# A change to a kernel

A Trainium2 kernel in raw Bass. Each change is traced through the code before it is run; then its result is given, and at the end why.

## The inputs

From the reference program:

~~~python
kernel_name = 'mk_flamingo_gated_d4_seqx_r8_6d53f1'
~~~

The reference program's inputs, by name, type and shape:

~~~text
x: float32 [16, 256, 128]
ctx_1024: float32 [16, 64, 128]
mask_Bx1xSxS2_ik1: int32 [16, 1, 256, 64]
g_xattn: float32 [4]
g_ffn: float32 [4]
L0_xattn_WQ: float32 [16, 128, 64]
L0_xattn_WK: float32 [16, 128, 64]
L0_xattn_WV: float32 [16, 128, 64]
L0_xattn_WO: float32 [1024, 128]
L0_ffn_weight: float32 [128, 128]
L0_ffn_bias: float32 [128]
L0_ffn_delta_w: float32 [128, 4]
L0_ffn_delta_act: float32 [1]
L1_xattn_Wv: float32 [8, 8]
L1_xattn_Wk: float32 [8, 8]
L1_xattn_Wq: float32 [8, 8]
L1_ffn_proj: float32 [128, 16]
L1_ffn_C1: float32 [16, 64]
L1_ffn_Win1: float32 [129, 64]
L1_ffn_Wout1: float32 [512, 64]
L1_ffn_C2: float32 [16, 64]
L1_ffn_Win2: float32 [513, 64]
L1_ffn_Wout2: float32 [128, 64]
L2_xattn_w_sim: float32 [384]
L2_xattn_b_sim: float32 [1]
L2_xattn_W_qv: float32 [512, 128]
L2_xattn_b_qv: float32 [128]
L2_ffn_input_ids: int32 [2, 64]
L2_ffn_gate_w: float32 [16, 128]
L2_ffn_gate_b: float32 [16]
L2_ffn_w13: float32 [16, 128, 128]
L2_ffn_w2: float32 [16, 128, 64]
L2_ffn_w13_s: float32 [128, 128]
L2_ffn_w2_s: float32 [128, 64]
L3_xattn_Wq: float32 [128, 128]
L3_xattn_bq: float32 [128]
L3_xattn_Wk: float32 [128, 128]
L3_xattn_bk: float32 [128]
L3_xattn_Wv: float32 [128, 128]
L3_xattn_bv: float32 [128]
L3_xattn_Wp: float32 [128, 128]
L3_xattn_bp: float32 [128]
L3_ffn_Wg: float32 [128, 8]
L3_ffn_W_in: float32 [8, 128, 512]
L3_ffn_W_out: float32 [8, 256, 128]
~~~

## The kernel

This version passes the check below. Parts that the changes do not touch are left out, as marked.

~~~python
import concourse.bass as bass
from concourse import mybir
from contextlib import ExitStack
class Steps:
    def __init__(self, eng, sem):
        self.eng, self.sem, self.n, self.base = eng, sem, 0, 0
    def __call__(self, ins):
        ins.then_inc(self.sem, 1)
        self.n += 1
        self.eng.wait_ge(self.sem, self.base + self.n)
    def loop(self, start, end, per, body):
        before = self.n
# ... lines 13 to 17 left out
def flamingo_stack(nc, A, out):
    f32, bf16, i32, u32 = mybir.dt.float32, mybir.dt.bfloat16, mybir.dt.int32, mybir.dt.uint32
    ALU, ACT, AX = mybir.AluOpType, mybir.ActivationFunctionType, mybir.AxisListType
    MUL, ADD, SUB, MAX, MIN = ALU.mult, ALU.add, ALU.subtract, ALU.max, ALU.min
    ds = bass.ds
    B, S, D, T = 16, 256, 128, 64
    NT = B * S // 128
    H, HD = 16, D // 16
    TPG = 4
    NG = NT // TPG
    BPG = TPG * 128 // S
    GW = TPG * 128
    HT = H * T
    LN_EPS = 1e-5
# ... lines 32 to 38 left out
    with ctx:
# ... lines 40 to 47 left out
        stats = sb("stats", [128, NT, 6])
        mean, rstd = sb("mean", [128, NT]), sb("rstd", [128, NT])
        lnt = sb("lnt", [128, 4, NT])
        ctxT = sb("ctxT", [128, B * T])
        big_a, big_b = sb("big_a", [128, B * HT]), sb("big_b", [128, B * HT])
        att = sb("att", [128, 4 * HT])
        probs = att[:, 0:2 * HT].rearrange("p (j n) -> p j n", j=2)
        probsT = att[:, 2 * HT:4 * HT].rearrange("p (j n) -> p j n", j=2)
        vals = sb("vals", [128, 8, 128])
        xn = sb("xn", [128, 2, TPG, D])
        xnT = sb("xnT", [128, 2, GW])
# ... lines 59 to 64 left out
        ident = sb("ident", [128, 128])
# ... lines 66 to 74 left out
        ones = sb("ones", [1, 128])
        warm = sb("warm", [1, 8])
        rows = sb("rows", [1, 4, D])
        wblk = sb("wblk", [128, 3, D])
# ... lines 79 to 88 left out
        psum = ctx.enter_context(nc.psum_tensor("bank", [128, 8 * 512], f32))
        bank = [psum[:, 512 * i:512 * (i + 1)] for i in range(8)]
# ... lines 91 to 93 left out
        dve_step, pool_step = sem("dve_step"), sem("pool_step")
# ... lines 95 to 97 left out
        g_built, stats_ready = sem("g_built"), sem("stats_ready")
        biased = sem("biased")
        layer_done = sem("layer_done")
        class Att:
            def __init__(self):
                self.xn, self.xT, self.xT_evac = sem("att_xn"), sem("att_xT"), sem("att_xT_evac")
# ... lines 104 to 107 left out
                self.o, self.o_read, self.normed = sem("att_o"), sem("att_o_read"), sem("att_normed")
        class Narrow:
            def __init__(self):
                self.xn, self.xT, self.xT_evac = sem("n_xn"), sem("n_xT"), sem("n_xT_evac")
# ... lines 112 to 119 left out
        class Front:
            def __init__(self):
                self.xn, self.xT, self.xT_evac = sem("front_xn"), sem("front_xT"), sem("front_xT_evac")
                self.lg, self.lg_evac = sem("front_lg"), sem("front_lg_evac")
        att_sems, narrow = Att(), Narrow()
# ... lines 125 to 197 left out
        NC2, LAG = NE2 // 2 + 1, 4
# ... lines 199 to 215 left out
        idx2, slots3 = scratch(big_b, 3328, 128, TOP3, NT), scratch(big_b, 3392, 128, TOP3, NT).bitcast(i32)
# ... lines 217 to 221 left out
        token, slot_no = scratch(big_b, 3712, 128, NT).bitcast(i32), scratch(big_b, 3744, 128, ST3).bitcast(i32)
        slot_f, numbers3 = scratch(big_b, 3754, 128, ST3), scratch(big_b, 3764, 128, NE3, ST3).bitcast(i32)
        second, gate3 = scratch(big_b, 3844, 128, NE3, ST3), scratch(big_b, 3924, 128, TOP3, NT)
        deviation, var3, tmp3 = (lnt[:, k] for k in range(3))
        pr, small3 = scratch(att, 0, 128, NT, NE3 + TOP3), scratch(att, 384, 128, 8, TOP3, NT)
        limits = scratch(att, 896, 128, NE3, NT)
        slot_var, slot_root, slot_tmp, slot_shift = (scratch(att, 1920 + 80 * k, 128, NE3, ST3) for k in range(4))
# ... lines 229 to 235 stand in the diff
        zs, dz, ztmp, s1, s2, et1, et2, scan0 = (scratch(big_a, 512 * k, 128, NT, E1) for k in range(8))
        small = scratch(big_a, 4096, 128, 8, NT)
        a4, aT = scratch(big_a, 4352, 128, TPG, 128), scratch(big_a, 4864, 48, GW)
        g1s, g2s, z1s, z2s = (scratch(big_a, 5376 + 512 * k, 128, GW) for k in range(4))
# ... lines 240 to 246 left out
        g1, g3 = (store[:, 0:B * HT // 2].rearrange("p (b n) -> p b n", b=B) for store in (big_b, big_a))
        @block.sync
        def _(sp):
            for dst, src in ((wkT, "wkT0"), (wqT, "wqT0")):
                sp.dma_start(dst, A[src]).then_inc(dma_wqk, 16)
            for dst, src in ((wvT, "wvT0"), (wo, "wo0")):
                sp.dma_start(dst, A[src]).then_inc(dma_wvo, 16)
            sp.dma_start(ctxT[:, :], A["ctxT"]).then_inc(dma_ctx, 16)
            for dst, src in ((head_of, "head_of"), (tg, "gates"), (ident, "ident"), (identb, "identb"), (tri, "tri"),
                             (onesb, "onesb")):
                sp.dma_start(dst[:, :], A[src]).then_inc(dma_const, 16)
            for half in range(2):
                sp.dma_start(causal[T * half:T * half + T, :], A["causal"]).then_inc(dma_const, 16)
                sp.dma_start(negI[64 * half:64 * half + 64, :], A["negI"][:, 0:HT // 2]).then_inc(dma_const, 16)
            for r in range(4):
                for part in range(2):
                    at = 32 * r + 8 * part
                    sp.dma_start(spread8[at:at + 8, :], A["spread3"][0:8, 0:HT // 2]).then_inc(dma_const, 16)
# ... lines 265 to 267 left out
            sp.dma_start(wblk[:, :, :], A["blk1"]).then_inc(dma_blk, 16)
            for k, (dst, src) in enumerate(((deltas, "deltas"), (kconst, "kconst"), (rows, "rows"), (colb, "colb"),
                                            (gateb, "gateb"), (vbias3, "vbias3"), (wq0, "wq0"), (wp3, "wp3"))):
                sp.dma_start(dst[:], A[src]).then_inc(dma_late, 16)
            sp.wait_ge(fold_used, 1)
            for dst, src in early:
                sp.dma_start(dst, src).then_inc(dma_w[0], 16)
# ... lines 275 to 278 left out
            sp.dma_start(outs3.rearrange("(p r) d -> p r d", p=128),
                         blank[:, 0, 0:D].unsqueeze(1).broadcast_to([128, TOP3 * NT, D])).then_inc(dma_fill, 16)
            sp.wait_ge(layer_done, 1)
# ... lines 282 to 285 left out
            sp.wait_ge(layer_done, 3)
            for dst, src in ((w_in3, "w_in3"), (w_out3, "w_out3")):
                sp.dma_start(dst, A[src]).then_inc(dma_w[2], 16)
            sp.dma_start(wblk[:, :, :], A["blk3"]).then_inc(dma_blk, 16)
            for g in range(NG):
                sp.wait_ge(e.cT_evac, g + 1)
                sp.dma_start(gates2[g].rearrange("e (t p) -> (e t) p", p=128), cT).then_inc(dma_gates, 16)
                if g > 1:
                    sp.wait_ge(e.act, (NC2 - 1) * (g - 1))
# ... lines 295 to 321 left out
        def _(pe):
# ... lines 323 to 339 left out
            def attention0(s, G):
                def to_features(b):
                    pe.wait_ge(s.xn, b + 1)
                    if b:
                        pe.wait_ge(s.xT_evac, b)
                    for j in range(2):
                        mm = nc.tensor.transpose(bank[6][:, j * 128:(j + 1) * 128], xn[:, 0, j], ident[:, :])
                    mm.then_inc(s.xT, 1)
                def score(b, j, h):
                    pe.wait_ge(s.xT_evac, b + 1)
# ... lines 350 to 360 left out
                def maxima_transpose(b):
                    pe.wait_ge(s.xT_evac, min(b + 2, B))
                    pe.wait_ge(s.nmax, b + 1)
                    nc.tensor.transpose(bank[6][:, S:S + 64].bitcast(bf16), msplit[:, 0], identb[:, :]).then_inc(s.nmT, 1)
# ... lines 365 to 371 left out
                def values(b):
                    for r in (1, 0):
                        if b and r == 0:
                            pe.wait_ge(s.o_read, 2 * b)
# ... lines 376 to 398 left out
                for b in range(B):
# ... lines 400 to 409 left out
                    if b + 2 < B:
                        to_features(b + 2)
# ... lines 412 to 419 left out
                        maxima_transpose(b + 1)
                    pe.wait_ge(s.pT_evac, 4 * b + 3)
                    weighted(1, 0)
                    if b + 1 < B:
# ... lines 424 to 430 stand in the diff
                def to_features(b):
                    pe.wait_ge(s.xn, t0 + b + 1)
                    if b and not wide:
                        pe.wait_ge(s.xT_evac, t0 + b)
                    if b and wide:
# ... lines 436 to 447 stand in the diff
                        pe.wait_ge(s.free, 2 * t0 + 2 * b + j)
                    if b and j == 0 and wide:
                        pe.wait_ge(s.nmT_evac, t0 + b)
                        pe.wait_ge(s.v_evac, t0 + b)
                    if wide and b > 2 and j == 0:
                        pe.wait_ge(s.p_read, b - 2)
                    for g in range(2):
                        rows_g = slice(64 * g, 64 * g + 64)
                        mm = nc.tensor.matmul(bank[4 + g], feat(b)[rows_g, j * 128:(j + 1) * 128], G[rows_g, b, :],
                                              start=True, stop=wide)
                    if not wide:
                        for g in range(2):
                            rows_g = slice(64 * g, 64 * g + 64)
# ... lines 461 to 479 left out
                def maxima_transposes(b):
                    pe.wait_ge(s.split, t0 + b + 1)
                    if not wide:
                        pe.wait_ge(s.xT_evac, min(b + 2, B))
# ... lines 484 to 514 left out
                def output_tokens(b):
                    pe.wait_ge(s.o_evac, t0 + b + 1)
                    for j in range(2):
                        for c in range(2):
                            dst = bank[7][:, j * S:(j + 1) * S].rearrange("p (i c e) -> p i c e", i=4, c=2)[:, :, c]
# ... lines 520 to 531 left out
                def projection(b):
                    for j in range(2):
                        dst = bank[5][:, 128 + j * 128:128 + (j + 1) * 128]
# ... lines 535 to 569 left out
                def last_logits():
                    pe.wait_ge(front_sems.xT_evac, F3S["xT_evac"] + 1)
                    logits(xnT[:, 0, 0:S], bank[2][:, 0:16])
                def layer1():
# ... lines 574 to 579 left out
                    for b in range(B):
# ... lines 581 to 586 left out
                        if b + 2 < B:
                            to_features(b + 2)
                        if b + 1 < B:
                            values(b + 1)
                            natural(b + 1, 1)
                        weighted(b)
                        if b + 1 < B:
# ... lines 594 to 605 stand in the diff
                    for b in range(B):
                        if b:
                            output_tokens(b - 1)
                        if b + 2 < B:
                            to_features(b + 2)
# ... lines 611 to 613 left out
                        if b + 2 < B:
                            queries(b + 2)
# ... lines 616 to 637 left out
            def layer1_keys():
                pe.wait_ge(weights_ready, 1)
                for n in range(4):
# ... lines 641 to 643 left out
                    nc.tensor.matmul(bank[n][:, :], wblk[:, n // 2], src, start=True, stop=True).then_inc(keys_mm, 1)
            def similarity_tables():
# ... lines 646 to 650 left out
                for n in range(4):
                    dst = bank[(5, 6, 7, 3)[n]]
# ... lines 653 to 661 left out
            def quantised_ffn():
                pe.wait_ge(weights_ready, 2)
                nc.tensor.transpose(bank[2][:, 0:128], wq0[:, :], ident[:, :]).then_inc(kernel0_mm, 1)
# ... lines 665 to 670 left out
                def turn(g, first=False, last=False):
# ... lines 672 to 674 left out
                    for j in range(TPG):
                        dst = bank[1][:, j * 128:(j + 1) * 128]
# ... lines 677 to 687 left out
            def mumoe():
# ... lines 689 to 693 left out
                def features(g):
                    if g in (0, 1, 2):
                        pe.wait_ge(front_sems.xn, g + 1)
                    else:
                        pe.wait_ge(r_xn, g - 2)
                    if g > 1:
                        pe.wait_ge(front_sems.xT_evac, g - 1)
# ... lines 701 to 704 left out
                def logits(g):
                    pe.wait_ge(front_sems.xT_evac, g + 1)
# ... lines 707 to 784 left out
            def similarity_attention():
                pe.wait_ge(m.g2, 3)
                def features(g):
                    pe.wait_ge(m.xn, g + 1)
# ... lines 789 to 791 left out
                def similarities(g):
                    pe.wait_ge(m.xT_evac, g + 1)
# ... lines 794 to 821 left out
                def pooled_transpose(g):
                    pe.wait_ge(m.row, g + 1)
                    nc.tensor.transpose(bank[6][:, 8:10], hrow, ident[0:2, 0:2]).then_inc(m.hcT, 1)
# ... lines 825 to 835 left out
                def outputs_attended(g):
                    pe.wait_ge(m.prod, g + 1)
                    if g:
                        pe.wait_ge(m.o_read, g)
# ... lines 840 to 878 left out
            def experts2():
                def features(g):
                    pe.wait_ge(front_sems.xn, F2S["xn"] + g + 1)
# ... lines 882 to 886 left out
                def logits(g):
                    pe.wait_ge(front_sems.xT_evac, F2S["xT_evac"] + g + 1)
# ... lines 889 to 893 left out
                def gate_transpose(g):
                    pe.wait_ge(e.routed, g + 1)
                    nc.tensor.transpose(bank[7][0:64, 0:128], comb2.rearrange("p e t -> p (e t)"), ident[:, :]).then_inc(e.cT, 1)
                def up(n):
                    g, c = divmod(n, NC2)
                    if n > 2:
                        pe.wait_ge(e.used, n - 2)
# ... lines 901 to 904 left out
                def down(n):
                    g, c = divmod(n, NC2)
                    w = 128 if c < NC2 - 1 else F2
                    if c < NC2 - 1:
                        pe.wait_ge(e.act, (NC2 - 1) * g + c + 1)
                    else:
                        pe.wait_ge(e.used, n + 1)
                    if c == 0 and g:
                        pe.wait_ge(e.o_read, g)
                    for j in range(TPG):
                        mm = nc.tensor.matmul(bank[6][:, j * 128:(j + 1) * 128], act2[0:w, n % LAG, j * 128:(j + 1) * 128],
                                              w2T[0:w, c], start=(c == 0 and j == 0), stop=(c == NC2 - 1 and j == TPG - 1))
                    mm.then_inc(e.down, 1)
                features(0)
                logits(0)
                for n in range(NC2 * NG):
                    g, c = divmod(n, NC2)
# ... lines 922 to 924 left out
                    if g + 1 < NG:
                        if c == (4 if g == 0 else 0):
                            features(g + 1)
                        if c == (6 if g == 0 else 2):
                            logits(g + 1)
                        if c == (8 if g == 0 else 6):
# ... lines 931 to 938 stand in the diff
                    ex, i, n = chunks[q]
                    pe.wait_ge(k3.normed, q + 1)
                    if q:
                        pe.wait_ge(m.xT_evac, T3 + q)
                    for j in range(n):
                        mm = nc.tensor.transpose(bank[0][:, j * 128:(j + 1) * 128], xs[:, ex, i + j, 0:D], ident[:, :])
                    mm.then_inc(m.xT, 1)
                def up(q):
                    ex, i, n = chunks[q]
                    pe.wait_ge(m.xT_evac, T3 + q + 1)
# ... lines 949 to 958 left out
                def down(q):
                    ex, i, n = chunks[q]
                    pe.wait_ge(e.act, e3["act"] + 2 * q + 2)
                    if q:
                        pe.wait_ge(e.o_read, e3["o_read"] + q)
                    for j in range(n):
                        for f in range(2):
                            mm = nc.tensor.matmul(bank[7][:, j * 128:(j + 1) * 128], hf[:, q % 2, f, j * 128:(j + 1) * 128],
                                                  w_out3[:, 2 * ex + f], start=f == 0, stop=f == 1)
                    mm.then_inc(e.o, 1)
# ... lines 969 to 983 left out
            pe.wait_ge(layer_done, 1)
            quantised_ffn()
            pe.wait_ge(layer_done, 2)
            pe.wait_ge(g_built, B)
            pe.wait_ge(pool_set, 2)
            narrow_attention(1, narrow, g1)
            pe.wait_ge(layer_done, 3)
            mumoe()
            pe.wait_ge(layer_done, 4)
            pe.wait_ge(dma_w[1], 3 * 16)
            similarity_attention()
            pe.wait_ge(layer_done, 5)
# ... lines 996 to 1005 stand in the diff
        def _(act):
            def fold_weights():
                for n in range(0, 8, 2):
                    act.wait_ge(kernel0_mm, n + 1)
                    act.wait_ge(kernel0_evac, n)
                    src = bank[n][:, :]
                    if n < 4:
                        nc.scalar.copy(wqkT[:, 4 * n:4 * n + 4], src.rearrange("p (h d) -> p h d", h=4)).then_inc(kernel0_evac, 1)
                    else:
                        m = 2 * (n - 4)
                        for par in range(2):
                            cp = nc.scalar.copy(wvo[:, par, m:m + 2],
# ... lines 1018 to 1025 left out
            def attention0(s):
                scale = 64 ** -0.5
                def norms(b):
# ... lines 1029 to 1034 left out
                    ins.then_inc(s.xn, 1)
                def feature_evac(b):
                    act.wait_ge(s.xT, b + 1)
                    nc.scalar.copy(xnT[:, 0, 0:S], bank[6][:, 0:S]).then_inc(s.xT_evac, 1)
                def maxima_evac(b):
                    act.wait_ge(s.nmT, b + 1)
                    nc.scalar.copy(msplitT[:, 0:128], bank[6][:, S:S + 64].bitcast(bf16)).then_inc(s.nmT_evac, 1)
                def exponentials(b):
                    act.wait_ge(s.shifted, b + 1)
                    for j in range(2):
                        for h in range(2):
                            nc.scalar.activation(probs[:, j, h * 512:(h + 1) * 512], bank[2 * j + h][:, :],
                                                 ACT.Exp, scale=scale).then_inc(s.exp, 1)
# ... lines 1048 to 1059 left out
                for b in range(B):
                    exponentials(b)
                    for n, r in enumerate((1, 0)):
                        act.wait_ge(s.v, 2 * b + n + 1)
                        nc.scalar.copy(vals[:, 4 * r:4 * r + 4], bank[4 + r][:, :].rearrange("p (c d) -> p c d", c=4)) \
# ... lines 1065 to 1071 left out
                    turned_evac(b, 2)
                    if b + 1 < B:
                        maxima_evac(b + 1)
                    turned_evac(b, 3)
            def narrow_attention(L, s, scale):
# ... lines 1077 to 1086 stand in the diff
                    nmT = bank[4][:, 0:128] if wide else bank[6][:, S:S + 128]
                    nc.scalar.copy(msplitT[:, :], nmT.bitcast(bf16)).then_inc(s.nmT_evac, 1)
                def exponentials(b):
                    act.wait_ge(s.shifted, t0 + b + 1)
                    for half in range(2):
                        nc.scalar.activation(pT[:, 2 * half:2 * half + 2].rearrange("p i c s -> p (i c s)"),
                                             psum[:, 1024 * half:1024 * (half + 1)], ACT.Exp, scale=scale).then_inc(s.exp, 1)
                def output_evac(b):
                    act.wait_ge(s.o, t0 + b + 1)
                    nc.scalar.copy(oF.rearrange("p c s -> p (c s)"), bank[7]).then_inc(s.o_evac, 1)
                def turned_evac(b):
                    act.wait_ge(s.yT, b + 1)
                    if b:
                        nc.scalar.copy(xnT[:, :, S:2 * S], bank[6].rearrange("p (n s) -> p n s", n=2)).then_inc(s.yT_evac, 1)
                    else:
                        nc.scalar.copy(xnT[:, 1, S:2 * S], bank[6][:, S:2 * S]).then_inc(s.yT_evac, 1)
                def last_features():
                    act.wait_ge(front_sems.xT, F3S["xT"] + 1)
                    nc.scalar.copy(xnT[:, 0, 0:S], bank[0][:, 0:S]).then_inc(front_sems.xT_evac, 1)
# ... lines 1106 to 1113 stand in the diff
                        feature_evac(b + 2)
                    output_evac(b)
                    if wide and b + 2 < B:
                        query_evac(b + 2)
                    if wide and b:
# ... lines 1119 to 1121 left out
                if wide:
# ... lines 1123 to 1125 left out
                    nc.scalar.activation(pr, pr, ACT.Exp).then_inc(k3.softmax, 1)
# ... lines 1127 to 1131 left out
            def exp2_deltas():
                nc.scalar.activation(deltas[:, :], deltas[:, :], ACT.Tanh, scale=4.0).then_inc(tables_done, 1)
                act.wait_ge(tables_done, 2)
                nc.scalar.activation(deltas[:, :], deltas[:, :], ACT.Exp, scale=0.5 * 0.6931471805599453).then_inc(tables_done, 1)
# ... lines 1136 to 1144 left out
            def quantised_ffn():
                act.wait_ge(kernel0_mm, 8 + 2 * H + 1)
                nc.scalar.copy(wq0T[:, :], bank[2][:, 0:128]).then_inc(kernel0_evac, 1)
                similarity_tables()
                with act.Fori(0, NG) as g:
                    act.wait_ge(q_xT, g + 1)
                    nc.scalar.copy(xnT[:, 0], bank[0][:, :]).then_inc(q_xT_evac, 1)
            def mumoe():
                def gate_evac(g):
                    act.wait_ge(r_aT, g + 1)
                    nc.scalar.copy(aT, bank[0][0:48, :]).then_inc(r_aT_evac, 1)
                def rank_gates(g, k):
                    act.wait_ge(r_g, g + 1)
                    nc.scalar.copy((g1s, g2s)[k], bank[1 + k][:, :]).then_inc(r_g_evac, 1)
                def feature_evac(g):
                    act.wait_ge(front_sems.xT, g + 1)
                    nc.scalar.copy(xnT_all[:, g * GW:(g + 1) * GW], bank[4 + g % 2 if g < NG - 1 else 7][:, :]) \
                        .then_inc(front_sems.xT_evac, 1)
# ... lines 1163 to 1205 left out
            def similarity_attention():
                def feature_evac(g):
                    act.wait_ge(m.xT, g + 1)
                    nc.scalar.copy(xnT[:, g % 2], bank[0][:, :]).then_inc(m.xT_evac, 1)
                feature_evac(0)
                for g in range(NG):
                    act.wait_ge(m.sub, g + 1)
                    nc.scalar.activation(p4, p4, ACT.Exp).then_inc(m.exp, 1)
# ... lines 1214 to 1217 left out
                    nc.scalar.copy(p4T, bank[2][0:T, :]).then_inc(m.pT_evac, 1)
                    if g + 1 < NG:
                        feature_evac(g + 1)
            def experts2():
                def features(g):
                    act.wait_ge(front_sems.xT, F2S["xT"] + g + 1)
                    nc.scalar.copy(xnT_all[:, g * GW:(g + 1) * GW], bank[7][:, :]).then_inc(front_sems.xT_evac, 1)
                def scores(g):
                    act.wait_ge(front_sems.lg, F2S["lg"] + g + 1)
                    nc.scalar.activation(lg[:, TPG * g:TPG * g + TPG, :], bank[7][:, 0:TPG * NE2].rearrange(
                        "p (j e) -> p j e", j=TPG), ACT.Sigmoid).then_inc(front_sems.lg_evac, 1)
                def gate_evac(g):
                    act.wait_ge(e.cT, g + 1)
                    if g:
                        act.wait_ge(dma_gates, 16 * g)
                    nc.scalar.copy(cT, bank[7][0:64, 0:128]).then_inc(e.cT_evac, 1)
                features(0)
                scores(0)
                for n in range(NC2 * NG):
                    g, c = divmod(n, NC2)
                    w = 128 if c < NC2 - 1 else F2
                    act.wait_ge(e.h, n + 1)
                    if n > 2:
                        act.wait_ge(e.used, n - 2)
                    nc.scalar.activation(sg[0:w, n % 3], bank[2 * (n % 3)][0:w, :], ACT.Silu).then_inc(e.nonlinear, 1)
                    if n == 0:
                        gate_evac(0)
                    if g + 1 < NG:
                        if c == (4 if g == 0 else 0):
                            features(g + 1)
                        if c == (6 if g == 0 else 2):
                            scores(g + 1)
                        if c == (8 if g == 0 else 6):
                            gate_evac(g + 1)
            def experts3():
# ... lines 1253 to 1260 left out
                def features(q):
# ... lines 1262 to 1265 left out
                    nc.scalar.copy(xsT[:, q % 2, 0:w], bank[0][:, 0:w]).then_inc(m.xT_evac, 1)
# ... lines 1267 to 1294 left out
            def ln_roots(n):
                if n > 0:
                    nc.scalar.activation(warm[:, n:n + 1], ones[0:1, 0:1], ACT.Sqrt)
                act.wait_ge(ln_var, n + 1)
                nc.scalar.activation(rstd[:, :], lnt[:, 3], ACT.Sqrt).then_inc(ln_root, 1)
# ... lines 1300 to 1308 left out
            act.wait_ge(layer_done, 1)
            ln_roots(1)
            quantised_ffn()
            act.wait_ge(layer_done, 2)
            ln_roots(2)
            narrow_attention(1, narrow, D ** -0.5)
            act.wait_ge(layer_done, 3)
            ln_roots(3)
            mumoe()
            act.wait_ge(layer_done, 4)
            ln_roots(4)
            similarity_attention()
            act.wait_ge(layer_done, 5)
            ln_roots(5)
            for n in range(2):
                act.wait_ge(keys_mm, 4 + n + 1)
                nc.scalar.activation(khat[:, n * 512:(n + 1) * 512], bank[n][:, :], ACT.Identity,
                                     bias=colb[:, COL_BK:COL_BK + 1]).then_inc(keys_evac, 1)
# ... lines 1327 to 1334 stand in the diff
        def _(pool):
            step = Steps(pool, pool_step)
            def spread_keys(G):
                with pool.Fori(0, B) as b:
                    nc.gpsimd.tensor_tensor(G[:, ds(b, 1), :].rearrange("p a (h t) -> p (a h) t", h=H // 2),
                                            khat[:, ds(b * T, T)].unsqueeze(1).broadcast_to([128, H // 2, T]),
                                            head8[:, :].unsqueeze(2).broadcast_to([128, H // 2, T]), MUL).then_inc(g_built, 1)
            def attention_norms(n, s):
                t0 = (n - 1) * B
                pool.wait_ge(stats_ready, (1, 4)[n - 1])
# ... lines 1345 to 1350 stand in the diff
                    ins.then_inc(s.xn, 1)
                    if n == 2:
                        pool.wait_ge(s.xn, t0 + b + 1)
                        tiles = x[:, 2 * b:2 * b + 2, :]
                        nc.gpsimd.tensor_tensor(tiles, tiles, pbias3[:, :].unsqueeze(1).broadcast_to([128, 2, D]),
# ... lines 1356 to 1366 left out
            def mumoe():
# ... lines 1368 to 1370 left out
                pool.wait_ge(stats_ready, 2)
# ... lines 1372 to 1409 left out
            def similarity_rows():
# ... lines 1411 to 1419 left out
                pool.drain().then_inc(m.g2, 1)
            def similarity_norms():
                pool.wait_ge(stats_ready, 3)
                pool.wait_ge(m.xn, 1)
                for g in range(1, NG):
# ... lines 1425 to 1429 left out
                    ins.then_inc(m.xn, 1)
            def norms_and_keys():
                def norms(g):
# ... lines 1433 to 1437 left out
                    ins.then_inc(front_sems.xn, 1)
# ... lines 1439 to 1442 left out
                pool.wait_ge(front_sems.xn, F2S["xn"] + 1)
# ... lines 1444 to 1451 left out
            def blank_rows():
                step(nc.gpsimd.memset(blank, 0.0))
                nc.gpsimd.memset(blank[:, :, ID], float(NOWHERE)).then_inc(pool_set, 1)
# ... lines 1455 to 1471 left out
            def from_slots():
                q = 0
                for ex in range(NE3):
                    for i in range(ST3):
                        if i % TPG == 0:
                            q += 1
                            pool.wait_ge(e.o_read, e3["o_read"] + q)
                        if i % TPG == 0:
                            pool.wait_ge(k3.numbered, LOAD_OF[q - 1] + 1)
                        nc.gpsimd.indirect_dma_start(
                            outs3, bass.IndirectOffsetOnAxis(numbers3[:, ex, i:i + 1].bitcast(u32), 0), xs[:, ex, i, 0:D], None,
                            bounds_check=TOP3 * B * S - 1, oob_is_err=False).then_inc(dma_slots, 16)
# ... lines 1484 to 1499 left out
            pool.wait_ge(layer_done, 1)
# ... lines 1501 to 1506 left out
            pool.wait_ge(layer_done, 3)
# ... lines 1508 to 1518 left out
        def _(dve):
            step = Steps(dve, dve_step)
            tensor_scalar, tensor_tensor, stt = (nc.vector.tensor_scalar, nc.vector.tensor_tensor,
# ... lines 1522 to 1548 left out
            def inverse_root(dst, v, root, r, t):
                step(nc.vector.reciprocal(r, root))
                step(tensor_tensor(t, r, r, MUL))
                step(stt(t, t, -0.5, v, MUL, MUL))
                step(stt(dst, t, 1.5, r, ADD, MUL))
            def ln_statistics(n):
                me, ve, mo, vo = (stats[:, :, k] for k in (1, 2, 4, 5))
                step(tensor_tensor(lnt[:, 0], me, mo, SUB))
                step(tensor_tensor(mean[:, :], me, mo, ADD))
                step(tensor_scalar(mean[:, :], mean[:, :], 0.5, None, MUL))
                step(tensor_tensor(lnt[:, 1], ve, vo, ADD))
                step(stt(lnt[:, 2], lnt[:, 0], 0.25, lnt[:, 0], MUL, MUL))
                step(stt(lnt[:, 3], lnt[:, 1], 1.0 / D, lnt[:, 2], MUL, ADD))
# ... lines 1562 to 1567 stand in the diff
                view = x[:, ds(t, tiles), :]
                gate = tg[:, n // 2 + 4 * (n % 2):n // 2 + 4 * (n % 2) + 1]
                stt(view, o.rearrange("p (j d) -> p j d", d=D), gate, view, MUL, ADD).then_inc(out_read, 1)
                dve.wait_ge(out_read, count)
                if statistics:
                    token_statistics(t, tiles)
            def token_statistics(t, tiles):
                for j in range(tiles):
                    nc.vector.bn_stats(stats[:, ds(t + j, 1), :].rearrange("p a k -> p (a k)"),
                                       x[:, ds(t + j, 1), :].rearrange("p a d -> p (a d)"))
            def attention0(s):
# ... lines 1579 to 1584 left out
                def split(b):
# ... lines 1586 to 1588 left out
                    tensor_tensor(parts[:, :, 8:16], both, parts[:, :, 0:8], SUB).then_inc(s.nmax, 1)
# ... lines 1590 to 1597 left out
                nc.vector.drain().then_inc(s.ready, 1)
                maxima(0)
                split(0)
                for b in range(B):
                    normalised(b, 0)
                    normalised(b, 1)
                    if b:
                        token_statistics(2 * b - 2, 2)
                    if b + 1 < B:
                        maxima(b + 1)
                        split(b + 1)
                    for j in range(2):
# ... lines 1610 to 1616 stand in the diff
                def maxima(b, j):
                    dve.wait_ge(s.nat, 2 * t0 + 2 * b + j + 1)
                    nc.vector.tensor_reduce(nmax[:, j], psum[:, 2048:3072].rearrange("p (h t) -> p h t", t=T),
                                            AX.X, MAX, negate=True).then_inc(s.free, 1)
                def split(b):
# ... lines 1622 to 1625 left out
                    tensor_tensor(parts[:, :, 4:8], both, parts[:, :, 0:4], SUB).then_inc(s.split, 1)
                def values(b):
# ... lines 1628 to 1631 left out
                    for a in range(2):
                        rows_a = slice(64 * a, 64 * a + 64)
                        dst = vz[rows_a, b % 2, :, 9 * a:9 * a + HD]
# ... lines 1635 to 1640 left out
                def output(b):
                    dve.wait_ge(s.oT, t0 + b + 1)
                    o = bank[7].rearrange("p (k e) -> p k e", e=32)[:, :, 0:18].rearrange("p k (a e) -> p k a e", a=2)
                    sums = rsum.rearrange("p j h -> p (j h)")[:, 0:32].rearrange("p (k a) -> p k a", a=2)
                    step(nc.vector.reciprocal(sums, o[:, :, :, HD]))
                    tensor_tensor(y.rearrange("p j (k a d) -> p (j k) a d", a=2, d=HD), o[:, :, :, 0:HD],
                                  sums.unsqueeze(3).broadcast_to([128, 16, 2, HD]), MUL).then_inc(s.y, 1)
# ... lines 1648 to 1659 left out
                def constants():
                    number = kconst[:, 2, 0:NE3]
                    nc.vector.memset(room[:, 0], float(CAP3))
                    tensor_scalar(origin[:, 0], number, float(CAP3), float(-NOWHERE), MUL, ADD)
                    step(tensor_scalar(origin[:, 1], number, float(CAP3), float(CAP3 - 1 - NOWHERE), MUL, ADD))
# ... lines 1665 to 1691 left out
                def slots(i):
                    tiles = slice(TPG * i, TPG * i + TPG)
                    wide = lambda v: v.unsqueeze(v.ndim).broadcast_to(list(v.shape) + [TPG])
# ... lines 1695 to 1703 left out
                    nc.vector.drain().then_inc(k3.slots, 1)
# ... lines 1705 to 1709 left out
                def layer1():
# ... lines 1711 to 1713 left out
                    for b in range(B):
# ... lines 1715 to 1719 left out
                        if b:
                            output(b - 1)
                        if b + 1 < B:
                            values(b + 1)
                            maxima(b + 1, 1)
                    added(B - 2)
# ... lines 1726 to 1736 stand in the diff
                        if b > 1:
                            moments(b - 2)
                        if b + 1 < B:
                            maxima(b + 1, 0)
# ... lines 1741 to 1776 left out
            def quantise(dst, src, nblk, factor):
                blocks = src.rearrange("p (n k) -> p n k", k=32)
                amax, scale, inv = (qsc[:, k, 0:nblk] for k in range(3))
                wide = [128, nblk, 32]
# ... lines 1781 to 1801 left out
            def quantised_ffn():
# ... lines 1803 to 1814 left out
                def output(g):
                    dve.wait_ge(q_o, g + 1)
                    residual(1, TPG * g, bank[1][:, :], q_o_read, g + 1, tiles=TPG)
# ... lines 1818 to 1823 left out
            class Entmax:
# ... lines 1825 to 1832 left out
                def wide(self, v):
# ... lines 1834 to 1879 left out
            def mumoe():
# ... lines 1881 to 1894 left out
                def output(g):
                    dve.wait_ge(r_o, g + 1)
                    residual(3, TPG * g, bank[7][:, :], r_o_read, g + 1, tiles=TPG)
# ... lines 1898 to 1935 left out
            def similarity_attention():
                for j in range(TPG):
                    ins = norm(xn[:, 0, j], j)
                ins.then_inc(m.xn, 1)
                step(nc.vector.memset(wt, 0.0))
                def similarities(g):
# ... lines 1942 to 1946 left out
                    tensor_tensor(p4, sim, peak.unsqueeze(2).broadcast_to([128, TPG, T]), SUB).then_inc(m.sub, 1)
# ... lines 1948 to 1952 left out
                def peak_of_batch(g):
                    dve.wait_ge(m.mT, g + 1)
                    nc.vector.tensor_reduce(mrow[:, 0:1], bank[6][0:2, 0:S], AX.X, MAX, negate=True).then_inc(m.peak, 1)
# ... lines 1956 to 1972 left out
                def product(g):
                    dve.wait_ge(m.hq, g + 1)
                    tensor_tensor(prT, bank[3][:, :], xnT[:, g % 2], MUL).then_inc(m.prod, 1)
                def output(g):
                    dve.wait_ge(m.o, g + 1)
                    residual(4, TPG * g, bank[4][:, :], m.o_read, g + 1, tiles=TPG, statistics=False)
# ... lines 1979 to 2007 left out
            def experts2():
                def norms():
                    for j in range(TPG):
                        ins = norm(xn[:, 0, j], j)
                    ins.then_inc(front_sems.xn, 1)
                def route(g):
# ... lines 2014 to 2030 left out
                    stt(comb2.rearrange("p e t -> p t e"), on2, 2.5, wide4(small2[:, 1]), MUL, MUL).then_inc(e.routed, 1)
                def used(n):
                    w = 128 if n % NC2 < NC2 - 1 else F2
                    dve.wait_ge(e.nonlinear, n + 1)
                    if n >= LAG:
                        dve.wait_ge(e.down, n - LAG + 1)
                    tensor_tensor(act2[0:w, n % LAG], sg[0:w, n % 3], bank[2 * (n % 3) + 1][0:w, :], MUL).then_inc(e.used, 1)
                def gate(n):
                    g, c = divmod(n, NC2)
                    if c == NC2 - 1:
                        return
                    if n == 0:
                        dve.wait_ge(dma_gb_first, 32)
                    elif c == (0 if g else FIRST2):
                        dve.wait_ge(dma_gb[g % 2], 32 * (g // 2 + 1))
                    dve.wait_ge(e.used, n + 1)
                    tensor_tensor(act2[:, n % LAG], act2[:, n % LAG], gb[:, g % 2, c], MUL).then_inc(e.act, 1)
                def output(g):
                    dve.wait_ge(e.down, NC2 * (g + 1))
                    residual(5, TPG * g, bank[6][:, :], e.o_read, g + 1, tiles=TPG, statistics=False)
                norms()
                route(0)
                for n in range(LAG):
                    used(n)
                for n in range(LAG - 1):
                    gate(n)
                for n in range(LAG, NC2 * NG):
                    g, c = divmod(n, NC2)
                    used(n)
# ... lines 2060 to 2072 stand in the diff
                for _ in range(3):
                    step(tensor_tensor(w, r, r, MUL))
                    step(stt(w, w, -0.5, v, MUL, MUL))
                    step(stt(r, w, 1.5, r, ADD, MUL))
            def gates3():
# ... lines 2078 to 2083 left out
                tensor_tensor(pr[:, :, 0:NE3], lg[:, :, 0:NE3], first.broadcast_to([128, NT, NE3]), SUB)
                tensor_tensor(pr[:, :, NE3:NE3 + TOP3], mx83[:, :, 0:TOP3], first.broadcast_to([128, NT, TOP3]),
                              SUB).then_inc(k3.softmax, 1)
# ... lines 2087 to 2106 left out
            def experts3():
                chunks = [(ex, i, min(TPG, ST3 - i)) for ex in range(NE3) for i in range(0, ST3, TPG)]
                def roots(n):
# ... lines 2110 to 2113 left out
                    stt(of(slot_shift), of(xs)[:, :, :, MEAN], -1.0, of(slot_root), MUL, MUL).then_inc(k3.root, 1)
                    stt(of(numbers3), of(second), float(B * S), of(xs)[:, :, :, ID], MUL, ADD).then_inc(k3.numbered, 1)
                def used(q):
# ... lines 2117 to 2124 left out
                def evacuated(q):
                    ex, i, n = chunks[q]
                    dve.wait_ge(e.o, e3["o"] + q + 1)
                    nc.vector.tensor_copy(xs[:, ex, i:i + n, 0:D], bank[7][:, 0:n * 128].rearrange("p (j d) -> p j d", d=D)
                                          ).then_inc(e.o_read, 1)
# ... lines 2130 to 2163 left out
            nc.vector.drain().then_inc(fold_used, 1)
            attention0(att_sems)
            nc.vector.drain().then_inc(layer_done, 1)
            dve.wait_ge(layer_done, 1)
            ln_statistics(1)
            quantised_ffn()
            nc.vector.drain().then_inc(layer_done, 1)
            dve.wait_ge(layer_done, 2)
            ln_statistics(2)
            nc.vector.drain().then_inc(stats_ready, 1)
            narrow_attention(1, narrow)
            nc.vector.drain().then_inc(layer_done, 1)
            dve.wait_ge(layer_done, 3)
            ln_statistics(3)
            nc.vector.drain().then_inc(stats_ready, 1)
            mumoe()
            nc.vector.drain().then_inc(layer_done, 1)
            dve.wait_ge(layer_done, 4)
            ln_statistics(4)
            nc.vector.drain().then_inc(stats_ready, 1)
            similarity_attention()
            step(tensor_scalar(y[:, 0], ident[:, :], -1.0 / D, None, ADD))
# ... lines 2186 to 2197 stand in the diff
    import ml_dtypes
    import numpy as np
    import concourse.bacc as bacc
    from concourse import mybir
# ... lines 2202 to 2204 left out
    arrays = {
        "ident": np.eye(128, dtype=np.float32),
# ... lines 2207 to 2254 left out
~~~

## The check

Each version is built for the chip and then run in the instruction-level simulator with its race detector on. The run must end, and the outputs must be finite and agree with the reference within bounds. A version can fail by a data race, a semaphore race, a deadlock, NaN or inf, wrong values, a read of memory that it has not written, or a refusal by the build. The simulator fills memory that was never written with NaN and refuses most reads of bytes that still belong to an earlier tile. The race detector takes semaphore waits and drains, with what follows from them, as order. Queue order serves between TensorE's matmuls and transposes, except in the row-tile case below; on another engine it does not order a compute instruction's write after an earlier compute instruction's read, whatever the distance. It also counts as data races, when nothing orders them, two engines on one PSUM bank and 32-partition quadrant, reads included; two matmuls from different row tiles of one tiling mode into one bank and quadrant; and two Pool instructions in which different Q7 cores both read or both write the same 16 partitions, the cores being counted from each operand's start partition. A wait on an engine's compute instruction covers its earlier compute instructions. Most reads of SBUF or PSUM bytes last written under another tensor's name are refused, padding included.

## Change 1, to the kernel above

~~~diff
--- before.py
+++ after.py
@@ -229,7 +229,8 @@
         mask_int = big_a[:, 0:B * S].bitcast(i32)
         notmask = big_a[:, B * S:B * S * 3 // 2].bitcast(bf16).rearrange("p (b s) -> p b s", b=B)
         pT = att[:, 0:2 * HT].rearrange("p (i c s) -> p i c s", i=4, c=2)
-        qT = att[:, 2 * HT + 512:2 * HT + 1024].rearrange("p (n s) -> p n s", n=2)
+        qT = vals[:, 4:8, :].rearrange("p (n a) d -> p n (a d)", n=2)
+        SETTLED = NT - TPG
         oF = att[:, 2 * HT:2 * HT + 512].rearrange("p (c s) -> p c s", c=2)
         vz = vals[:, 0:4, :].rearrange("p a d -> p (a d)").rearrange("p (n k e) -> p n k e", n=2, k=8)
         keys_mid = att[:, 0:B * T]
@@ -424,7 +425,7 @@
                         shift(b + 1)
                     pe.wait_ge(s.pT_evac, 4 * b + 4)
                     weighted(1, 1).then_inc(s.o, 1)
-            def narrow_attention(L, s, G):
+            def narrow_attention(L, s, G, down2=None):
                 wide, t0 = L == 3, 0 if L == 1 else B
                 def feat(b):
                     return qT[:, b % 2] if wide else xnT[:, b % 2, 0:S]
@@ -436,12 +437,16 @@
                         pe.wait_ge(s.q_evac, b)
                     if b > 3 and wide:
                         pe.wait_ge(s.yT_evac, b - 3)
+                    if b == 2 and wide:
+                        pe.wait_ge(e.o_read, NG)
+                    dst = bank[7 if wide and b < 2 else 6]
                     for j in range(2):
-                        mm = nc.tensor.transpose(bank[6][:, j * 128:(j + 1) * 128], xn[:, b % 2, j], ident[:, :])
+                        mm = nc.tensor.transpose(dst[:, j * 128:(j + 1) * 128], xn[:, b % 2, j], ident[:, :])
                     mm.then_inc(s.xT, 1)
                 def queries(b):
                     pe.wait_ge(s.xT_evac, t0 + b + 1)
-                    nc.tensor.matmul(bank[6][:, 0:S], wblk[:, 1], xnT[:, b % 2, 0:S], start=True, stop=True).then_inc(s.q, 1)
+                    dst = bank[7][:, S:2 * S] if b < 2 else bank[6][:, 0:S]
+                    nc.tensor.matmul(dst, wblk[:, 1], xnT[:, b % 2, 0:S], start=True, stop=True).then_inc(s.q, 1)
                 def natural(b, j):
                     pe.wait_ge(s.q_evac if wide else s.xT_evac, b + 1)
                     if b or j:
@@ -594,12 +599,19 @@
                             turned(b + 1)
                     output_tokens(B - 1)
                 def layer3():
-                    for b in range(2):
-                        to_features(b)
-                        queries(b)
+                    last = NC2 * NG - LAG
+                    to_features(0)
+                    down2(last)
+                    queries(0)
+                    down2(last + 1)
+                    pe.wait_ge(e.used, NC2 * NG)
                     natural(0, 0)
+                    to_features(1)
+                    down2(last + 2)
                     natural(0, 1)
+                    queries(1)
                     turned(0)
+                    down2(last + 3)
                     maxima_transposes(0)
                     values(0)
                     shift(0)
@@ -931,8 +943,7 @@
                             gate_transpose(g + 1)
                     if n >= LAG:
                         down(n - LAG)
-                for n in range(NC2 * NG - LAG, NC2 * NG):
-                    down(n)
+                return down
             def experts3():
                 chunks = [(ex, i, min(TPG, ST3 - i)) for ex in range(NE3) for i in range(0, ST3, TPG)]
                 def features(q):
@@ -996,10 +1007,9 @@
             pe.wait_ge(dma_blk, 32)
             layer3_keys()
             pe.wait_ge(keys_evac, 7)
-            experts2()
-            pe.wait_ge(layer_done, 6)
+            down2 = experts2()
             pe.wait_ge(g_built, 2 * B)
-            narrow_attention(3, narrow, g3)
+            narrow_attention(3, narrow, g3, down2)
             pe.wait_ge(dma_w[2], 2 * 16)
             experts3()
         @block.scalar
@@ -1077,10 +1087,10 @@
                 wide, t0 = L == 3, 0 if L == 1 else B
                 def feature_evac(b):
                     act.wait_ge(s.xT, t0 + b + 1)
-                    nc.scalar.copy(xnT[:, b % 2, 0:S], bank[6][:, 0:S]).then_inc(s.xT_evac, 1)
+                    nc.scalar.copy(xnT[:, b % 2, 0:S], bank[7 if wide and b < 2 else 6][:, 0:S]).then_inc(s.xT_evac, 1)
                 def query_evac(b):
                     act.wait_ge(s.q, b + 1)
-                    nc.scalar.activation(qT[:, b % 2], bank[6][:, 0:S], ACT.Identity,
+                    nc.scalar.activation(qT[:, b % 2], bank[7][:, S:2 * S] if b < 2 else bank[6][:, 0:S], ACT.Identity,
                                          bias=colb[:, COL_BQ:COL_BQ + 1]).then_inc(s.q_evac, 1)
                 def maxima_evac(b):
                     act.wait_ge(s.nmT, t0 + b + 1)
@@ -1106,8 +1116,12 @@
                 for b in range(2):
                     feature_evac(b)
                     if wide:
+                        if b == 0:
+                            nc.scalar.activation(warm[:, 1:2], ones[0:1, 0:1], ACT.Exp)
                         query_evac(b)
                 maxima_evac(0)
+                if wide:
+                    act.wait_ge(e.down, NC2 * NG)
                 for b in range(B):
                     exponentials(b)
                     if b + 2 < B:
@@ -1327,8 +1341,6 @@
             act.wait_ge(keys_mm, 7)
             nc.scalar.copy(wg3, bank[2][:, 0:NE3]).then_inc(keys_evac, 1)
             experts2()
-            act.wait_ge(layer_done, 6)
-            ln_roots(6)
             narrow_attention(3, narrow, HD ** -0.5)
             experts3()
         @block.gpsimd
@@ -1345,6 +1357,8 @@
                 for b in range(B):
                     if b > 1:
                         pool.wait_ge(s.xT, t0 + b - 1)
+                    if n == 2 and 2 * b == SETTLED:
+                        pool.wait_ge(stats_ready, 5)
                     for j in range(2):
                         t = 2 * b + j
                         ins = nc.gpsimd.tensor_scalar(xn[:, b % 2, j], x[:, t], mean[:, t:t + 1], rstd[:, t:t + 1], SUB, MUL)
@@ -1562,6 +1576,23 @@
                 tensor_scalar(lnt[:, 3], lnt[:, 3], LN_EPS, None, ADD).then_inc(ln_var, 1)
                 dve.wait_ge(ln_root, n + 1)
                 inverse_root(rstd[:, :], lnt[:, 3], rstd[:, :], lnt[:, 0], lnt[:, 1])
+            def moments_of(tiles):
+                me, ve, mo, vo = (stats[:, tiles, k] for k in (1, 2, 4, 5))
+                step(tensor_tensor(lnt[:, 0, tiles], me, mo, SUB))
+                step(tensor_tensor(mean[:, tiles], me, mo, ADD))
+                step(tensor_scalar(mean[:, tiles], mean[:, tiles], 0.5, None, MUL))
+                step(tensor_tensor(lnt[:, 1, tiles], ve, vo, ADD))
+                step(stt(lnt[:, 2, tiles], lnt[:, 0, tiles], 0.25, lnt[:, 0, tiles], MUL, MUL))
+            def first_root(tiles):
+                v, r = lnt[:, 3, tiles], rstd[:, tiles]
+                step(stt(v, lnt[:, 1, tiles], 1.0 / D, lnt[:, 2, tiles], MUL, ADD))
+                step(tensor_scalar(v, v, LN_EPS, None, ADD))
+                step(tensor_scalar(r.bitcast(i32), v.bitcast(i32), -0.5, float(0x5f3759df), MUL, ADD))
+            def better_root(tiles):
+                v, r, w = lnt[:, 3, tiles], rstd[:, tiles], lnt[:, 0, tiles]
+                step(tensor_tensor(w, r, r, MUL))
+                step(stt(w, w, -0.5, v, MUL, MUL))
+                step(stt(r, w, 1.5, r, ADD, MUL))
             def norm(dst, t):
                 return tensor_scalar(dst, x[:, t], mean[:, ds(t, 1)], rstd[:, ds(t, 1)], SUB, MUL)
             def residual(n, t, o, out_read, count, tiles=1, statistics=True):
@@ -1610,7 +1641,7 @@
                         dve.wait_ge(s.o, 2 * b + j + 1)
                         residual(0, 2 * b + j, bank[7 - 3 * j][:, 0:128], s.o_read, 2 * b + j + 1, statistics=False)
                 token_statistics(NT - 2, 2)
-            def narrow_attention(L, s):
+            def narrow_attention(L, s, output2=None):
                 wide, t0 = L == 3, 0 if L == 1 else B
                 n = 2 if L == 1 else 6
                 heads = "p (k a e) -> p k a e"
@@ -1726,11 +1757,21 @@
                     output(B - 1)
                     added(B - 1)
                 def layer3():
-                    constants()
                     maxima(0, 0)
                     maxima(0, 1)
                     split(0)
+                    output2(NG - 1)
                     values(0)
+                    token_statistics(SETTLED, TPG)
+                    rest = slice(SETTLED, NT)
+                    nc.vector.drain().then_inc(layer_done, 1)
+                    dve.wait_ge(layer_done, 7)
+                    moments_of(rest)
+                    first_root(rest)
+                    for _ in range(3):
+                        better_root(rest)
+                    nc.vector.drain().then_inc(stats_ready, 1)
+                    constants()
                     for b in range(B):
                         if b:
                             output(b - 1)
@@ -2060,13 +2101,22 @@
                     gate(n - 1)
                     if g and c == LAG - 1:
                         output(g - 1)
-                    if g and c == LAG + 1:
+                    if g and c == (LAG + 1 if g < NG - 1 else LAG):
                         token_statistics(TPG * (g - 1), TPG)
                     if g + 1 < NG and c == (7 if g == 0 else 4):
                         route(g + 1)
-                gate(NC2 * NG - 1)
-                output(NG - 1)
-                token_statistics(TPG * (NG - 1), TPG)
+                    if g == NG - 1 and c == LAG:
+                        nc.vector.drain().then_inc(layer_done, 1)
+                        dve.wait_ge(layer_done, 6)
+                        moments_of(slice(0, SETTLED))
+                    if g == NG - 1 and c == LAG + 1:
+                        first_root(slice(0, SETTLED))
+                        better_root(slice(0, SETTLED))
+                    if g == NG - 1 and c == LAG + 2:
+                        better_root(slice(0, SETTLED))
+                        better_root(slice(0, SETTLED))
+                        nc.vector.drain().then_inc(stats_ready, 1)
+                return output
             def newton_root(r, v, w, variance):
                 step(tensor_scalar(v, variance, LN_EPS, None, ADD))
                 step(tensor_scalar(r.bitcast(i32), v.bitcast(i32), -0.5, float(0x5f3759df), MUL, ADD))
@@ -2186,12 +2236,8 @@
             nc.vector.drain().then_inc(layer_done, 1)
             dve.wait_ge(layer_done, 5)
             ln_statistics(5)
-            experts2()
-            nc.vector.drain().then_inc(layer_done, 1)
-            dve.wait_ge(layer_done, 6)
-            ln_statistics(6)
-            nc.vector.drain().then_inc(stats_ready, 1)
-            narrow_attention(3, narrow)
+            output2 = experts2()
+            narrow_attention(3, narrow, output2)
             gates3()
             experts3()
 def kernel(**inputs):
~~~

### Trace

**Step 1. The diff in order.**
- Views: `qT` moves from `att[2560:3072]` to `vals[:, 4:8]`; new `SETTLED = NT - TPG`.
- PE `narrow_attention`: gains `down2`. In layer 3, features of b<2 go to bank 7 columns 0:256 and queries to 256:512. `to_features(2)` waits `e.o_read` ≥ NG.
- PE `layer3` prologue interleaves the last four `down`s and adds a wait on `e.used`; `experts2` returns `down`; the `layer_done` 6 wait goes.
- ACT: bank 7 sources for b<2, an `Exp` into `warm[:, 1:2]`, a wait on `e.down`; `layer_done` 6 and `ln_roots(6)` go.
- Pool: extra wait `stats_ready` 5 at `2*b == SETTLED`.
- DVE: new `moments_of`, `first_root`, `better_root`; `layer3` takes `output2`, the last tiles' statistics and a later `constants()`; the `experts2` tail is rebuilt; `ln_statistics(6)` goes.

**Step 2. Constants.** NT = 16*256/128 = 32, TPG = 4, NG = 8, SETTLED = 28. `comb2` fills 64 rows as (e t), t = 4, so NE2 = 16 and NC2 = 9. Chunks number 72. `last` = 68, so `down2` runs 68, 69, 70, 71. In g = 7, c runs 0 to 8, so LAG, LAG+1 and LAG+2 (4, 5, 6) all occur. At b = 14, 2b = 28 and Pool's new wait fires once.

**Step 3. Do the downs still get their inputs?** `down(70)` has c = 7 and waits `e.act` ≥ 8*7+8 = 64. The removed `gate(71)` had c = 8 and returned at once; `gate(n - 1)` at n = 71 supplies `gate(70)`, the 64th increment. `down(71)` waits `e.used` ≥ 72. DVE's `used(71)` waits `e.down` ≥ 68, met by `down(67)` inside the PE loop at n = 71. No cycle here.

**Step 4. Bank 7, first write by `to_features(0)`.** Its last experts2 reader is ACT's `gate_evac(7)` of `bank[7][0:64, 0:128]`. PE waits only `s.xn` ≥ 17. Is that reader done? Pool writes `xn` after `stats_ready` 4, which DVE raises at n = 69. Before that, `gate(63)` (g = 7, c = 0) waited `dma_gb[1]`; the gate loads go through `gates2`, which SP stores after `e.cT_evac` ≥ g+1. The middle DMA lines are left out, but the data path needs that store. PE's own earlier bank 7 writes are in its queue order.

**Step 5. Bank 7, the rest.** `queries(0)` waits `xT_evac` ≥ 17, so ACT's read of columns 0:256 has ended. `to_features(1)` waits `s.q_evac` ≥ 1, so the query read has ended. `queries(1)` waits `xT_evac` ≥ 18. The later user is `weighted(0)`, which needs the exponentials; ACT issues these after `query_evac(1)`, and a wait on an engine's compute instruction covers its earlier compute instructions. `start=True` on the queries clears only bits of bank 7, where nothing accumulates.

**Step 6. Bank 6.** The down group stays open across the new instructions. Would any of them clear its bits? The Trainium skill's PSUM page says a first matmul clears its whole bank in the quadrants written. Transposes go to bank 7, queries to 7, natural scores to 4 and 5, `maxima_transposes` in wide form to 4, exponentials are read from 0 to 3. Nothing printed touches bank 6 until `to_features(2)`, which waits `e.o_read` ≥ 8, after DVE's `output2(7)` has read it.

**Step 7. Banks 0 to 5.** `up` uses `2*(n % 3)` and the next one. `pe.wait_ge(e.used, NC2 * NG)` stands before `natural(0, 0)`; `used(71)` itself follows `e.nonlinear` 72, so ACT's and DVE's reads are both over. The removed `layer_done` wait is replaced for these banks.

**Step 8. A cycle in the prologue?** DVE: `maxima(0,0)`, `maxima(0,1)`, `split(0)`, then `output2(7)` waiting `e.down` ≥ 72. PE: `natural(0,1)` needs `s.free`, given by `maxima(0,0)`; the `down`s precede `maxima_transposes(0)`, which needs `split`. ACT waits `q` and `nmT`, then `e.down`. PE's `to_features(1)` needs Pool's second norm, which needs only `stats_ready` 4. The body of `turned(0)` is left out, but nothing printed makes it wait on something later.

**Step 9. Statistics.** At g = 7, c = 3 `output(6)` finishes tiles 24:28; c = 4 runs `token_statistics(24, 4)`, a drain and a wait for 6. The moments then cover 0:28. Every DVE instruction in `moments_of`, `first_root` and `better_root` uses `step`. Is `mean` still being read by the norms for layer 5? Those norms feed `xn`, features, logits and `route(7)`, which DVE ran earlier. Likewise PE's old reads of `xn` precede Pool's overwrite. For 28:32: `output2(7)`, statistics, drain, wait for 7, moments, three Newton passes, `stats_ready` 5. Pool's tiles below 28 are disjoint from DVE's writes. Earlier increments shown give 1, 2, 3; the new ones are 4 and 5.

**Step 10. `x`.** Pool's in-place `pbias3` add on tile pair b starts after statistics of tiles 0:28, and at b = 14 after `stats_ready` 5. DVE's `residual` touches 28:32 before that. Ordered.

**Step 11. `att` and `vals`.** Layer 3's `pT` and `oF` lie in `att`. ACT's `act.wait_ge(e.down, NC2 * NG)` precedes `exponentials(0)`, so the last reads of `act2` and `sg` are over wherever they lie. `vz` is written after `output2`. The new `qT` has shape [128, 2, 256] and misses `vals[0:4]`; `query_evac` writes it before natural reads it. Whether some scratch lies in `vals[4:8]` is left out.

**Step 12. Small items.** The `warm[:, 1:2]` rewrite follows `ln_roots(1)` through `ln_root` and later `layer_done` waits. The root estimate has the operand form already in `newton_root`, with equal 4-byte dtypes; three Newton passes from it reach fp32 accuracy. `constants()` runs later, still before DVE's loop. `layer_done` 6 arriving early matters only to waiters in left-out lines.

**Step 13. Weighing.** The riskiest new access is the bank 7 write by `to_features(0)` beside ACT's gate read, closed by the chain from `e.cT_evac` through the gate loads to `stats_ready` 4. Next is bank 6, closed by `pe.wait_ge(e.o_read, NG)`. No fault follows from the printed lines. The remaining risk is aliasing in left-out scratch views. The forecast is a pass.

Verdict before the run: it passes the check (chance of passing: 77 in 100).

### Result

The version passed the check.

## Why change 1 passed

A near version failed with a data race:

~~~text
RaceCondition: Single-core race (core 0)
READ(stats) without proper synchronization with prior op WRITE(stats) which is DVE instruction #1434, but this READ is only synchronized with DVE instructions through #1431.
Prior Instruction I-10738 : DVE BNStats out=[dt.float32@stats_set+144:[[192, 128], [1, 6]]] in=[dt.float32@xw_set+3144:[[4192, 128], [1, 128]]] 
Current Instruction I-10742 : DVE TensorTensor out=[dt.float32@lnt_set:[[128, 128], [1, 28]]] in=[dt.float32@stats_set+1:[[192, 128], [6, 28]], dt.float32@stats_set+4:[[192, 128], [6, 28]]] op=AluOpType.subtract  update:S[dve_step]++1
~~~

From that version to this one:

~~~diff
--- before.py
+++ after.py
@@ -1766,5 +1766,5 @@
                     rest = slice(SETTLED, NT)
                     nc.vector.drain().then_inc(layer_done, 1)
-                    dve.wait_ge(layer_done, 6)
+                    dve.wait_ge(layer_done, 7)
                     moments_of(rest)
                     first_root(rest)
@@ -2107,4 +2107,6 @@
                         route(g + 1)
                     if g == NG - 1 and c == LAG:
+                        nc.vector.drain().then_inc(layer_done, 1)
+                        dve.wait_ge(layer_done, 6)
                         moments_of(slice(0, SETTLED))
                     if g == NG - 1 and c == LAG + 1:
~~~

The riskiest new order is DVE's early moments. At g = 7, c = 4, `token_statistics(TPG * (g - 1), TPG)` writes `stats` tiles 24 to 27 with `bn_stats` instructions that increment nothing, and `moments_of(slice(0, SETTLED))` then reads tiles 0 to 27.

This version puts `nc.vector.drain().then_inc(layer_done, 1)` and `dve.wait_ge(layer_done, 6)` between them. The near version lacked both. Its message names I-10738, a BNStats writing at offset 144 = 24 × 6, so tile 24, and I-10742, a subtract over 28 tiles. That read was covered only through DVE instruction 1431, and the write is 1434. Instruction 1431 is likely the residual that `dve.wait_ge(out_read, count)` waited for, with `used` and `gate` between. The `step` inside `moments_of` waits after its own instruction, so it cannot protect its own read.

The rule comes from the check's description, the message and the Trainium skill's VectorE page: for the detector, a same-engine read after write on VectorE needs a wait or an explicit drain, and the automatic pipeline flush does not make it safe. The new drain takes `layer_done` to 6, so the one before `moments_of(rest)` takes it to 7. Left at 6, that second wait would already be met by the first drain's increment; not run. In the kernel before the change, a drain and `dve.wait_ge(layer_done, 6)` stood between all of layer 5's statistics and `ln_statistics(6)`.

On a chip. No chip run of this version is shown, and a pass in the simulator leaves that open.

The trace in hindsight. The forecast was right. Step 9 decided it: it placed the statistics of tiles 24:28, "a drain and a wait for 6", then the moments over 0:28, and for the rest a wait for 7. That is the pair the near version broke, although step 13 ranked the bank 7 write as riskier. Steps 4, 8, 11 and 12 rested in part on left-out lines: the gate loads, the body of `turned(0)`, scratch views in `vals[4:8]`, and other waiters on `layer_done`. The pass settles these doubts for the checker.

To carry over. When statistics are consumed earlier on the same VectorE queue, check that a drain or semaphore wait stands between the non-incrementing `bn_stats` writes and the first read. Then recount every later wait on the semaphore that the added drain increments.
